# Macaron block: half feed-forward, multi-head self-attention, half feed-forward, with residuals

A Trainium2 kernel in raw Bass, and a series of changes to it. Each change is traced through the code, then its result is given.

The kernel keeps all 4096 rows of `x` in SBUF and works on them in eight blocks of 512: a gated FFN added with weight 0.5, multi-head attention, then the FFN again, each after a normalisation built from `bn_stats`. Queries and keys are split into three bf16 parts, stored to DRAM scratch and reloaded as stacks, so that one bf16 matmul sums all products of the parts. In attention the vector engine reduces each row's negated maximum, GpSimd splits it into three bf16 parts, the tensor engine transposes them through `ps_m`, and DMAs place them as three extra rows of `q_stack`, so that `scores_b` yields scores with the maximum already subtracted. The single bank `ps_m` is shared by `transpose_max` with `read_max` and by `transpose_o` with `write_rows`, in alternation over 32 units (16 groups, two halves). Each engine runs its own program, and counting semaphores such as `m_transposed`, `m_rows_ready`, `o_transposed` and `rows_written` order all of them.

## The inputs

The reference program's inputs, by name, type and shape:

~~~text
L0_attn_x: float32 [4, 1024, 128]
L0_attn_qkv_w: float32 [384, 128]
L0_attn_qkv_b: float32 [384]
L0_attn_out_w: float32 [128, 128]
L0_attn_out_b: float32 [128]
L0_ffn_w_gate: int32 [384, 128]
L0_ffn_w_up: int32 [384, 128]
L0_ffn_w_down: int32 [128, 384]
~~~

## The kernel

This version passes the check below.

~~~python
from contextlib import ExitStack
import concourse.bass as bass
from concourse import mybir
ALU = mybir.AluOpType
ACT = mybir.ActivationFunctionType
AX = mybir.AxisListType
F32 = mybir.dt.float32
BF16 = mybir.dt.bfloat16
I32 = mybir.dt.int32
P = 128
BATCH, SEQ, DIM = 4, 1024, 128
HEADS = 16
DH = DIM // HEADS
HID = 384
SCALE_INT8 = 1.0 / 127.0
SCALE_QK = float(DH) ** -0.5
EPS = 1e-5
ROWS = BATCH * SEQ
TILES = ROWS // P
BLK = 512
BT = BLK // P
NBLK = ROWS // BLK
CH = HID // P
GH = 4
BG = HEADS // GH
GROUPS = BATCH * BG
UQ = 512
KT = SEQ // P
STEPS = KT
LEAD = 3
O_STEP = 2
M_STEP = 6
PARTS = 3
QK_ROWS = PARTS * PARTS * DH
ALL_ROWS = QK_ROWS + PARTS
NBUF = 2
VW = 32
LOADS = 1 + PARTS
def past(count):
    return not isinstance(count, int) or count > 0
def run_blocks(eng, step, after_first=None, before_last=None):
    step(0, 0, 0)
    if after_first:
        after_first()
    step(1, 1, 0)
    with eng.Fori(1, NBLK // 2 - 1) as i:
        step(2 * i, 0, i)
        step(2 * i + 1, 1, i)
    if before_last:
        before_last()
    step(NBLK - 2, 0, NBLK // 2 - 1)
    step(NBLK - 1, 1, NBLK // 2 - 1)
def run_groups(eng, step):
    step(0, 0, 0)
    step(1, 1, 0)
    with eng.Fori(1, GROUPS // NBUF - 1) as i:
        for k in range(NBUF):
            step(i * NBUF + k, k, i)
    step(GROUPS - 2, 0, GROUPS // NBUF - 1)
    step(GROUPS - 1, 1, GROUPS // NBUF - 1)
def macaron(nc, x_in, wqkv_t, qk_b, v_b, wo_t, out_b, wg_t, wu_t, wd_t, out):
    with ExitStack() as ctx:
        def sb(name, shape, dt):
            return ctx.enter_context(nc.sbuf_tensor(name, shape, dt))
        def psum(name, shape):
            return ctx.enter_context(nc.psum_tensor(name, shape, F32))
        def sem(name):
            return ctx.enter_context(nc.semaphore(name))
        q_scr = nc.dram_tensor("q_parts_scratch", [GROUPS, PARTS, DH, GH, SEQ], BF16).ap()
        k_scr = nc.dram_tensor("k_parts_scratch", [GROUPS, PARTS, DH, GH, SEQ], BF16).ap()
        x = sb("x", [P, TILES, DIM], F32)
        stats = sb("stats", [P, TILES, 6], F32)
        mean = sb("mean", [P, TILES], F32)
        rstd = sb("rstd", [P, TILES], F32)
        ln_a = sb("ln_a", [P, TILES], F32)
        ln_b = sb("ln_b", [P, TILES], F32)
        ln_d = sb("ln_d", [P, TILES], F32)
        ln_c = sb("ln_c", [P, TILES], F32)
        eps = sb("eps", [P, 1], F32)
        xn = sb("xn", [P, 2, BT, DIM], F32)
        xT = sb("xT", [P, 2, BLK], F32)
        wi = sb("wi", [P, 3, HID], I32)
        w_gate = sb("w_gate", [P, HID], F32)
        w_up = sb("w_up", [P, HID], F32)
        w_down = sb("w_down", [P, CH, DIM], F32)
        w_qkv = sb("w_qkv", [P, 3 * DIM], F32)
        w_out = sb("w_out", [P, DIM], F32)
        b_qk = sb("b_qk", [P, 2], F32)
        b_v = sb("b_v", [P, 1], F32)
        b_out = sb("b_out", [P, DIM], F32)
        ident = sb("ident", [P, P], F32)
        ident_b = sb("ident_b", [P, P], BF16)
        silu = sb("silu", [P, CH, BLK], F32)
        hid = sb("hid", [P, 2, CH, BLK], F32)
        parts = sb("parts", [P, BATCH, 2, PARTS, SEQ], BF16)
        resid = sb("resid", [P, 2, 2, BLK], F32)
        v_all = sb("v_all", [P, GROUPS, KT, GH * DH], F32)
        v_stage = sb("v_stage", [P, NBUF, KT, GH, VW], F32)
        q_stack = sb("q_stack", [P, NBUF, GH, SEQ], BF16)
        k_stack = sb("k_stack", [P, NBUF, GH, SEQ], BF16)
        probs = sb("probs", [P, 2, GH, UQ], F32)
        nmax = sb("nmax", [P, 2, GH, BT], F32)
        zero = sb("zero", [P, 1], F32)
        m_res = sb("m_res", [P, GH, BT], F32)
        m_parts = sb("m_parts", [P, 2, GH, PARTS, BT], BF16)
        m_rows = sb("m_rows", [2 * PARTS * BT, 2, 2, P], BF16)
        o_sb = sb("o_sb", [P, UQ], F32)
        o_inv = sb("o_inv", [P, BT, GH], F32)
        att = (parts[:, 0:2].rearrange("p b t i r -> p (b t i r)").bitcast(F32)[:, 0:ROWS]
               .rearrange("p (g k e) -> p g k e", g=GROUPS, k=KT))
        att_stage = sb("att_stage", [P, 2, BT, DIM], F32)
        attT = sb("attT", [P, 2, BLK], F32)
        def block_part(b, par, t, i):
            return parts[:, bass.ds(b, 1), t, i, par * BLK:(par + 1) * BLK].rearrange("p o r -> p (o r)")
        ps_a = [psum(f"ps_a{h}", [P, 2, 512]) for h in range(2)]
        ps_b = [psum(f"ps_b{h}", [P, 512]) for h in range(2)]
        ps_o = psum("ps_o", [P, 512])
        ps_m = psum("ps_m", [P, 512])
        gate_bank = [ps_a[0][:, 0, :], ps_a[1][:, 0, :], ps_b[0][:, :]]
        up_bank = [ps_a[0][:, 1, :], ps_a[1][:, 1, :], ps_b[1][:, :]]
        q_bank = [ps_a[0][:, 0, :], ps_a[0][:, 1, :]]
        k_bank = [ps_a[1][:, 0, :], ps_a[1][:, 1, :]]
        v_bank = [ps_b[0][:, :], ps_b[1][:, :]]
        m_psum = ps_m[:, :].bitcast(BF16)[0:2 * PARTS * BT, 0:2 * P]
        o_psum = ps_m[:, :].rearrange("p (q h c) -> p q h c", q=BT, h=GH)
        x_loaded = [sem(f"x_loaded{i}") for i in range(2)]
        ffn_w_loaded = sem("ffn_w_loaded")
        attn_w_loaded = sem("attn_w_loaded")
        consts_set = sem("consts_set")
        zeroed = sem("zeroed")
        weights_ready = sem("weights_ready")
        stats_done = sem("stats_done")
        ln_chain = sem("ln_chain")
        var_ready = sem("var_ready")
        std_ready = sem("std_ready")
        xn_ready = sem("xn_ready")
        xT_done = sem("xT_done")
        xT_copied = sem("xT_copied")
        gate_done = sem("gate_done")
        up_done = sem("up_done")
        silu_done = sem("silu_done")
        hid_done = sem("hid_done")
        down_done = sem("down_done")
        res_done = sem("res_done")
        q_done = sem("q_done")
        k_done = sem("k_done")
        v_done = sem("v_done")
        v_copied = sem("v_copied")
        hi_done = sem("hi_done")
        resid_done = sem("resid_done")
        q_mid_done = sem("q_mid_done")
        k_mid_done = sem("k_mid_done")
        q_low_done = sem("q_low_done")
        k_low_done = sem("k_low_done")
        stored = sem("stored")
        qk_loaded = [sem(f"qk_loaded{i}") for i in range(NBUF)]
        v_staged = sem("v_staged")
        a_ready = sem("a_ready")
        max_done = sem("max_done")
        split_chain = sem("split_chain")
        m_split = sem("m_split")
        m_transposed = sem("m_transposed")
        m_rows_ready = sem("m_rows_ready")
        m_loaded = [sem(f"m_loaded{i}") for i in range(2)]
        s_ready = sem("s_ready")
        exp_done = sem("exp_done")
        pv_done = sem("pv_done")
        o_copied = sem("o_copied")
        o_transposed = sem("o_transposed")
        inv_done = sem("inv_done")
        rows_written = sem("rows_written")
        bias_added = sem("bias_added")
        staged = sem("staged")
        attT_done = sem("attT_done")
        attT_copied = sem("attT_copied")
        proj_done = sem("proj_done")
        proj_added = sem("proj_added")
        out_stored = sem("out_stored")
        block = ctx.enter_context(nc.Block())
        @block.sync
        def _(sp):
            x_t = x_in.rearrange("(t p) d -> p t d", p=P)
            for b in range(BATCH):
                sp.dma_start(x[:, KT * b:KT * (b + 1), :],
                             x_t[:, KT * b:KT * (b + 1), :]).then_inc(x_loaded[min(b, 1)], 16)
            def store(b):
                for t, scr, ready in ((0, q_scr, q_low_done), (1, k_scr, k_low_done)):
                    sp.wait_ge(ready, 2 * b + 2)
                    for i in range(PARTS):
                        dst = scr[bass.ds(BG * b, BG), i].rearrange("g d h t -> g (d h) t")
                        sp.dma_start(dst, parts[:, bass.ds(b, 1), t, i, :].rearrange("p o r -> p (o r)"))\
                            .then_inc(stored, 16)
            def load_stacks(g, c):
                k_parts = k_scr[bass.ds(g, 1)].rearrange("o i d h t -> o (i d) (h t)")
                sp.dma_start(k_stack[0:QK_ROWS, c, :, :],
                             k_parts.broadcast_to((PARTS, PARTS * DH, GH * SEQ))).then_inc(qk_loaded[c], 16)
                for i in range(PARTS):
                    lo = i * PARTS * DH
                    q_part = q_scr[bass.ds(g, 1), i].rearrange("o d h t -> o d (h t)")
                    sp.dma_start(q_stack[lo:lo + PARTS * DH, c, :, :],
                                 q_part.broadcast_to((PARTS, DH, GH * SEQ))).then_inc(qk_loaded[c], 16)
            store(0)
            sp.wait_ge(stored, 16 * 2 * PARTS)
            sp.wait_ge(zeroed, 1)
            load_stacks(0, 0)
            with sp.Fori(1, BATCH) as b:
                store(b)
            sp.wait_ge(stored, 16 * 2 * PARTS * BATCH)
            load_stacks(1, 1)
            def load_max(v, half, c):
                sp.wait_ge(m_rows_ready, v + 1)
                for h in range(GH):
                    dst = q_stack[QK_ROWS:ALL_ROWS, c, h, half * UQ:(half + 1) * UQ]
                    lo = h % 2 * PARTS * BT
                    sp.dma_start(dst.rearrange("i (t q) -> i t q", t=BT),
                                 m_rows[lo:lo + PARTS * BT, half, h // 2, :]).then_inc(m_loaded[half], 16)
            load_max(0, 0, 0)
            def group(g, c, i):
                load_max(2 * g + 1, 1, c)
                if not (isinstance(g, int) and g == GROUPS - 1):
                    load_max(2 * g + 2, 0, 1 - c)
                if not (isinstance(g, int) and g + NBUF >= GROUPS):
                    sp.wait_ge(s_ready, GH * STEPS * 2 * (g + 1))
                    load_stacks(g + NBUF, c)
            run_groups(sp, group)
            out_t = out.rearrange("(t p) d -> p t d", p=P)
            def write(n, par, b):
                sp.wait_ge(res_done, NBLK + n + 1)
                sp.dma_start(out_t[:, bass.ds(BT * n, BT), :],
                             x[:, bass.ds(BT * n, BT), :]).then_inc(out_stored, 16)
            run_blocks(sp, write)
            sp.wait_ge(out_stored, 16 * NBLK)
        @block.gpsimd
        def _(pool):
            pool.memset(ident[:], 0.0).then_inc(split_chain, 1)
            pool.memset(ident_b[:], 0.0).then_inc(split_chain, 1)
            pool.wait_ge(split_chain, 2)
            pool.affine_select(out=ident[:], in_=ident[:], compare_op=ALU.not_equal, fill=1.0, base=0,
                               pattern=[[-1, P]], channel_multiplier=1)
            pool.affine_select(out=ident_b[:], in_=ident_b[:], compare_op=ALU.not_equal, fill=1.0, base=0,
                               pattern=[[-1, P]], channel_multiplier=1).then_inc(consts_set, 1)
            pool.memset(v_stage[:], 0.0).then_inc(split_chain, 1)
            pool.wait_ge(split_chain, 3)
            pool.memset(v_stage[:, :, :, :, DH:DH + 1], 1.0)
            pool.memset(q_stack[:], 0.0)
            pool.memset(zero[:, :], 0.0)
            pool.memset(k_stack[:], 1.0).then_inc(zeroed, 1)
            def split_block(n, par, b):
                pool.wait_ge(resid_done, 2 * n + 2)
                pool.tensor_tensor(block_part(b, par, 1, 1), resid[:, par, 1, :],
                                   zero[:, :].broadcast_to((P, BLK)), ALU.add).then_inc(k_mid_done, 1)
                pool.wait_ge(k_mid_done, n + 1)
                pool.tensor_tensor(block_part(b, par, 1, 2), resid[:, par, 1, :], block_part(b, par, 1, 1),
                                   ALU.subtract).then_inc(k_low_done, 1)
            pool.wait_ge(zeroed, 1)
            run_blocks(pool, split_block)
            def stage_v(g, c):
                if past(g - NBUF + 1):
                    pool.wait_ge(pv_done, 2 * STEPS * (g - NBUF + 1))
                pool.tensor_tensor(v_stage[:, c, :, :, 0:DH],
                                   v_all[:, bass.ds(g, 1), :, :].rearrange("p o k (h d) -> p (o k) h d", h=GH),
                                   zero[:, :].unsqueeze(2).unsqueeze(3).broadcast_to((P, KT, GH, DH)),
                                   ALU.add).then_inc(v_staged, 1)
            def split_max(v, half):
                m, hi, mid, low = (nmax[:, half], m_parts[:, half, :, 0, :], m_parts[:, half, :, 1, :],
                                   m_parts[:, half, :, 2, :])
                pool.wait_ge(max_done, GH * BT * (v + 1))
                if past(v - 1):
                    pool.wait_ge(m_transposed, v - 1)
                z = zero[:, :].unsqueeze(2).broadcast_to((P, GH, BT))
                pool.tensor_tensor(hi, m, z, ALU.add).then_inc(split_chain, 1)
                pool.wait_ge(split_chain, 3 * v + 4)
                pool.tensor_tensor(m_res[:], m, hi, ALU.subtract).then_inc(split_chain, 1)
                pool.wait_ge(split_chain, 3 * v + 5)
                pool.tensor_tensor(mid, m_res[:], z, ALU.add).then_inc(split_chain, 1)
                pool.wait_ge(split_chain, 3 * v + 6)
                pool.tensor_tensor(low, m_res[:], mid, ALU.subtract).then_inc(m_split, 1)
            pool.wait_ge(v_copied, NBLK)
            stage_v(0, 0)
            split_max(0, 0)
            def group(g, c, i):
                last = isinstance(g, int) and g == GROUPS - 1
                if not last:
                    stage_v(g + 1, 1 - c)
                split_max(2 * g + 1, 1)
                if not last:
                    split_max(2 * g + 2, 0)
            pool.wait_ge(xn_ready, 2 * NBLK)
            pool.wait_ge(attn_w_loaded, 16 * 5)
            pool.tensor_tensor(x[:], x[:], b_out[:, :].unsqueeze(1).broadcast_to((P, TILES, DIM)),
                               ALU.add).then_inc(bias_added, 1)
            run_groups(pool, group)
        @block.scalar
        def _(act):
            act.dma_start(wi[:, 0, :], wg_t).then_inc(ffn_w_loaded, 16)
            act.dma_start(wi[:, 1, :], wu_t).then_inc(ffn_w_loaded, 16)
            act.dma_start(wi[:, 2, :].rearrange("p (c d) -> p c d", c=CH),
                          wd_t.rearrange("(c p) d -> p c d", p=P)).then_inc(ffn_w_loaded, 16)
            def load_attention_weights():
                act.dma_start(w_qkv[:, :], wqkv_t).then_inc(attn_w_loaded, 16)
                act.dma_start(w_out[:, :], wo_t).then_inc(attn_w_loaded, 16)
                act.dma_start(b_qk[:, :], qk_b).then_inc(attn_w_loaded, 16)
                act.dma_start(b_v[:, :], v_b.rearrange("(p o) -> p o", o=1)).then_inc(attn_w_loaded, 16)
                act.dma_start(b_out[:, :], out_b.rearrange("(o d) -> o d", o=1)
                              .broadcast_to((P, DIM))).then_inc(attn_w_loaded, 16)
            def std(k, lo, hi):
                act.wait_ge(var_ready, k + 1)
                act.activation(rstd[:, lo:hi], ln_a[:, lo:hi], ACT.Sqrt, bias=eps[:, 0:1]).then_inc(std_ready, 1)
            def copy_xT(L, par):
                act.wait_ge(xT_done, L + 1)
                act.copy(xT[:, par, :], ps_m[:, :]).then_inc(xT_copied, 1)
            def ffn(f0, l0, after_first=None):
                def step(n, par, b):
                    f = f0 + n
                    for c in range(CH):
                        if c == CH - 1 and not (isinstance(n, int) and n == NBLK - 1):
                            copy_xT(l0 + n + 1, 1 - par)
                        act.wait_ge(gate_done, CH * f + c + 1)
                        if past(CH * f + c + 1 - CH):
                            act.wait_ge(hid_done, CH * f + c + 1 - CH)
                        act.activation(silu[:, c, :], gate_bank[c], ACT.Silu).then_inc(silu_done, 1)
                run_blocks(act, step, after_first)
            std(0, 0, KT)
            copy_xT(0, 0)
            load_attention_weights()
            ffn(0, 0, lambda: std(1, KT, TILES))
            std(2, 0, TILES - BT)
            copy_xT(NBLK, 0)
            std(3, TILES - BT, TILES)
            def qkv_step(n, par, b):
                for t, bank, done in ((0, q_bank[par], q_done), (1, k_bank[par], k_done)):
                    act.wait_ge(done, n + 1)
                    act.activation(block_part(b, par, t, 0), bank, ACT.Identity,
                                   bias=b_qk[:, t:t + 1]).then_inc(hi_done, 1)
                if not (isinstance(n, int) and n == NBLK - 1):
                    copy_xT(NBLK + n + 1, 1 - par)
                v_dst = v_all[:, bass.ds(BG * b, BG), par * BT:(par + 1) * BT, :].rearrange("p g t e -> p t g e")
                act.wait_ge(v_done, n + 1)
                act.copy(v_dst, v_bank[par].rearrange("p (t g e) -> p t g e", t=BT, g=BG)).then_inc(v_copied, 1)
            act.wait_ge(attn_w_loaded, 16 * 5)
            run_blocks(act, qkv_step)
            def unit(u, half):
                for s in range(STEPS):
                    g = STEPS * u + s
                    if s == 1 and past(u):
                        copy_o(u - 1)
                    for h in range(GH):
                        act.wait_ge(s_ready, GH * g + h + 1)
                        if h == 0 and past(g - 1):
                            act.wait_ge(pv_done, g - 1)
                        act.activation(probs[:, s % 2, h, :], ps_b[h % 2][:, :], ACT.Exp,
                                       scale=SCALE_QK).then_inc(exp_done, 1)
            def copy_o(u):
                act.wait_ge(pv_done, STEPS * (u + 1))
                if past(u):
                    act.wait_ge(o_transposed, u)
                act.copy(o_sb[:, :], ps_o[:, :]).then_inc(o_copied, 1)
            for half in range(2):
                unit(half, half)
            with act.Fori(1, GROUPS) as g:
                for half in range(2):
                    unit(2 * g + half, half)
            copy_o(2 * GROUPS - 1)
            def stage(n, par, b):
                if past(n - 1):
                    act.wait_ge(attT_done, n - 1)
                act.copy(att_stage[:, par, :, :].rearrange("p t (g e) -> p t g e", g=BG),
                         att[:, bass.ds(BG * b, BG), par * BT:(par + 1) * BT, :]
                         .rearrange("p g t e -> p t g e")).then_inc(staged, 1)
            def proj_step(n, par, b):
                if not (isinstance(n, int) and n == NBLK - 1):
                    stage(n + 1, 1 - par, b + par)
                act.wait_ge(attT_done, n + 1)
                if past(n - 1):
                    act.wait_ge(proj_done, n - 1)
                act.activation(attT[:, par, :], ps_b[par][:, :], ACT.Identity,
                               bias=b_v[:, 0:1]).then_inc(attT_copied, 1)
            act.wait_ge(rows_written, 2 * GROUPS)
            stage(0, 0, 0)
            run_blocks(act, proj_step)
            std(4, 0, TILES - 2 * BT)
            copy_xT(2 * NBLK, 0)
            std(5, TILES - 2 * BT, TILES)
            ffn(NBLK, 2 * NBLK)
        @block.vector
        def _(dve):
            dve.memset(eps[:, :], EPS).then_inc(consts_set, 1)
            chain = [0]
            def link(ins):
                chain[0] += 1
                ins.then_inc(ln_chain, 1)
                dve.wait_ge(ln_chain, chain[0])
            def variance(lo, hi):
                t = slice(lo, hi)
                mean_e, ss_e, mean_o, ss_o = stats[:, t, 1], stats[:, t, 2], stats[:, t, 4], stats[:, t, 5]
                dve.tensor_tensor(ln_c[:, t], ss_e, ss_o, ALU.add)
                dve.tensor_tensor(ln_d[:, t], mean_e, mean_o, ALU.add)
                link(dve.tensor_tensor(ln_a[:, t], mean_e, mean_o, ALU.subtract))
                dve.tensor_scalar(mean[:, t], ln_d[:, t], 0.5, None, ALU.mult)
                link(dve.scalar_tensor_tensor(ln_b[:, t], ln_a[:, t], 0.25, ln_a[:, t], ALU.mult, ALU.mult))
                dve.scalar_tensor_tensor(ln_a[:, t], ln_c[:, t], 1.0 / DIM, ln_b[:, t], ALU.mult,
                                         ALU.add).then_inc(var_ready, 1)
            def inverse(k, lo, hi):
                dve.wait_ge(std_ready, k + 1)
                link(dve.reciprocal(rstd[:, lo:hi], rstd[:, lo:hi]))
            def norm(n, L, par):
                if past(L - 1):
                    dve.wait_ge(xT_done, L - 1)
                for j in range(BT):
                    t = BT * n + j
                    ins = dve.tensor_scalar(xn[:, par, j, :],
                                            x[:, bass.ds(t, 1), :].rearrange("p o d -> p (o d)"),
                                            mean[:, bass.ds(t, 1)], rstd[:, bass.ds(t, 1)],
                                            ALU.subtract, ALU.mult)
                ins.then_inc(xn_ready, 1)
            def block_stats(n):
                for j in range(BT):
                    t = BT * n + j
                    ins = dve.bn_stats(stats[:, bass.ds(t, 1), :].rearrange("p o s -> p (o s)"),
                                       x[:, bass.ds(t, 1), :].rearrange("p o d -> p (o d)"))
                return ins
            def ffn(f0, l0, with_stats):
                def residual(n):
                    f = f0 + n
                    rows = x[:, bass.ds(BT * n, BT), :].rearrange("p t d -> p (t d)")
                    dve.wait_ge(down_done, f + 1)
                    dve.scalar_tensor_tensor(rows, ps_o[:, :], 0.5, rows, ALU.mult, ALU.add).then_inc(res_done, 1)
                    if with_stats:
                        dve.wait_ge(res_done, f + 1)
                        block_stats(n).then_inc(stats_done, 1)
                def step(n, par, b):
                    f = f0 + n
                    for c in range(CH):
                        dve.wait_ge(silu_done, CH * f + c + 1)
                        dve.wait_ge(up_done, CH * f + c + 1)
                        dve.tensor_tensor(hid[:, par, c, :], up_bank[c], silu[:, c, :],
                                          ALU.mult).then_inc(hid_done, 1)
                        if c == 0 and past(n):
                            residual(n - 1)
                    if f0 == 0 and isinstance(n, int) and n == 0:
                        inverse(1, KT, TILES)
                    if not (isinstance(n, int) and n >= NBLK - 2):
                        norm(n + 2, l0 + n + 2, par)
                return step, residual
            def x_stats(first, blocks):
                for n in blocks:
                    ins = block_stats(n)
                link(ins)
            dve.wait_ge(x_loaded[0], 16)
            x_stats(0, range(2))
            variance(0, KT)
            dve.wait_ge(ffn_w_loaded, 16 * 3)
            dve.tensor_scalar(w_gate[:, :], wi[:, 0, :], SCALE_INT8, None, ALU.mult)
            dve.tensor_scalar(w_up[:, :], wi[:, 1, :], SCALE_INT8, None, ALU.mult)
            dve.tensor_scalar(w_down[:, :, :].rearrange("p c d -> p (c d)"), wi[:, 2, :], SCALE_INT8, None,
                              ALU.mult).then_inc(weights_ready, 1)
            inverse(0, 0, KT)
            norm(0, 0, 0)
            norm(1, 1, 1)
            dve.wait_ge(x_loaded[1], 16 * (BATCH - 1))
            x_stats(1, range(2, NBLK))
            variance(KT, TILES)
            step, residual = ffn(0, 0, True)
            run_blocks(dve, step)
            dve.wait_ge(stats_done, NBLK - 1)
            variance(0, TILES - BT)
            inverse(2, 0, TILES - BT)
            norm(0, NBLK, 0)
            residual(NBLK - 1)
            dve.wait_ge(stats_done, NBLK)
            variance(TILES - BT, TILES)
            inverse(3, TILES - BT, TILES)
            norm(1, NBLK + 1, 1)
            def qkv_step(n, par, b):
                for t, bank in ((0, q_bank[par]), (1, k_bank[par])):
                    dve.wait_ge(hi_done, 2 * n + t + 1)
                    if t == 1 and past(n - 1):
                        dve.wait_ge(k_low_done, n - 1)
                    dve.scalar_tensor_tensor(resid[:, par, t, :], bank, b_qk[:, t:t + 1],
                                             block_part(b, par, t, 0), ALU.add,
                                             ALU.subtract).then_inc(resid_done, 1)
                dve.wait_ge(resid_done, 2 * n + 1)
                dve.tensor_copy(block_part(b, par, 0, 1), resid[:, par, 0, :]).then_inc(q_mid_done, 1)
                if not (isinstance(n, int) and n >= NBLK - 2):
                    norm(n + 2, NBLK + n + 2, par)
                dve.wait_ge(q_mid_done, n + 1)
                dve.tensor_tensor(block_part(b, par, 0, 2), resid[:, par, 0, :], block_part(b, par, 0, 1),
                                  ALU.subtract).then_inc(q_low_done, 1)
            dve.wait_ge(attn_w_loaded, 16 * 5)
            run_blocks(dve, qkv_step)
            def maxima(v, half, s):
                if s == 0 and past(v - 1):
                    dve.wait_ge(m_split, v - 1)
                for j in range(2):
                    h, t = 2 * (s % 2) + j, s // 2
                    dve.wait_ge(a_ready, 2 * (STEPS * v + s) + j + 1)
                    dve.tensor_reduce(nmax[:, half, h, t:t + 1], ps_a[j][:, :, :], AX.XY, ALU.max,
                                      negate=True).then_inc(max_done, 1)
            def read_max(v, v_group, v_half):
                dve.wait_ge(m_transposed, v + 1)
                if past(v_group):
                    dve.wait_ge(m_loaded[v_half], 16 * GH * v_group)
                dve.tensor_copy(m_rows[:, v_half, :, :].rearrange("p h q -> p (h q)"), m_psum).then_inc(m_rows_ready, 1)
            def write_rows(w, w_group, w_half):
                dve.wait_ge(o_transposed, w + 1)
                dve.reciprocal(o_inv[:, :, :], o_psum[:, :, :, DH]).then_inc(inv_done, 1)
                dve.wait_ge(inv_done, w + 1)
                dst = att[:, bass.ds(w_group, 1), w_half * BT:(w_half + 1) * BT, :]
                dve.tensor_tensor(dst.rearrange("p o q (h e) -> p (o q) h e", h=GH), o_psum[:, :, :, 0:DH],
                                  o_inv[:, :, :].unsqueeze(3).broadcast_to((P, BT, GH, DH)),
                                  ALU.mult).then_inc(rows_written, 1)
            for s in range(STEPS):
                maxima(0, 0, s)
            for s in range(LEAD):
                maxima(1, 1, s)
            read_max(0, 0, 0)
            def group(g):
                last = isinstance(g, int) and g == GROUPS - 1
                for half in range(2):
                    u = 2 * g + half
                    for s in range(STEPS):
                        if s + LEAD < STEPS:
                            if not (last and half == 1):
                                maxima(u + 1, 1 - half, s + LEAD)
                        elif not last:
                            maxima(u + 2, half, s + LEAD - STEPS)
                        if s == O_STEP and not (isinstance(g, int) and u == 0):
                            write_rows(u - 1, g + half - 1, 1 - half)
                        if s == M_STEP and not (last and half == 1):
                            read_max(u + 1, g + half, 1 - half)
            group(0)
            with dve.Fori(1, GROUPS - 1) as g:
                group(g)
            group(GROUPS - 1)
            write_rows(2 * GROUPS - 1, GROUPS - 1, 1)
            def proj_step(n, par, b):
                rows = x[:, bass.ds(BT * n, BT), :].rearrange("p t d -> p (t d)")
                dve.wait_ge(proj_done, n + 1)
                dve.tensor_tensor(rows, ps_a[par][:, 0, :], rows, ALU.add).then_inc(proj_added, 1)
                dve.wait_ge(proj_added, n + 1)
                block_stats(n).then_inc(stats_done, 1)
            def first_variance():
                dve.wait_ge(stats_done, 2 * NBLK - 2)
                variance(0, TILES - 2 * BT)
            dve.wait_ge(bias_added, 1)
            run_blocks(dve, proj_step, before_last=first_variance)
            inverse(4, 0, TILES - 2 * BT)
            norm(0, 2 * NBLK, 0)
            norm(1, 2 * NBLK + 1, 1)
            dve.wait_ge(stats_done, 2 * NBLK)
            variance(TILES - 2 * BT, TILES)
            inverse(5, TILES - 2 * BT, TILES)
            step, residual = ffn(NBLK, 2 * NBLK, False)
            run_blocks(dve, step)
            residual(NBLK - 1)
        @block.tensor
        def _(pe):
            def transpose_xn(L, par):
                pe.wait_ge(xn_ready, L + 1)
                if past(L):
                    pe.wait_ge(xT_copied, L)
                for j in range(BT):
                    mm = pe.transpose(ps_m[:, j * P:(j + 1) * P], xn[:, par, j, :], ident[:, :])
                mm.then_inc(xT_done, 1)
            def ffn(f0, l0):
                def hidden(n, par, c):
                    f = f0 + n
                    free = CH * f + c + 1 - CH
                    if c == 0:
                        pe.wait_ge(xT_copied, l0 + n + 1)
                    if past(free):
                        pe.wait_ge(silu_done, free)
                    pe.matmul(gate_bank[c], w_gate[:, c * P:(c + 1) * P], xT[:, par, :],
                              start=True, stop=True).then_inc(gate_done, 1)
                    if past(free):
                        pe.wait_ge(hid_done, free)
                    pe.matmul(up_bank[c], w_up[:, c * P:(c + 1) * P], xT[:, par, :],
                              start=True, stop=True).then_inc(up_done, 1)
                def down(n, par):
                    f = f0 + n
                    pe.wait_ge(hid_done, CH * (f + 1))
                    if past(f):
                        pe.wait_ge(res_done, f)
                    for j in range(BT):
                        for c in range(CH):
                            mm = pe.matmul(ps_o[:, j * P:(j + 1) * P], hid[:, par, c, j * P:(j + 1) * P],
                                           w_down[:, c, :], start=(c == 0), stop=(c == CH - 1))
                    mm.then_inc(down_done, 1)
                def step(n, par, b):
                    hidden(n, par, 0)
                    if past(n):
                        down(n - 1, 1 - par)
                    hidden(n, par, 1)
                    if not (isinstance(n, int) and n == NBLK - 1):
                        transpose_xn(l0 + n + 1, 1 - par)
                    hidden(n, par, 2)
                run_blocks(pe, step)
                down(NBLK - 1, 1)
            pe.wait_ge(consts_set, 2)
            transpose_xn(0, 0)
            pe.wait_ge(weights_ready, 1)
            ffn(0, 0)
            transpose_xn(NBLK, 0)
            def qkv_step(n, par, b):
                pe.wait_ge(xT_copied, NBLK + n + 1)
                if past(n - 1):
                    pe.wait_ge(resid_done, 2 * (n - 1))
                pe.matmul(q_bank[par], w_qkv[:, 0:DIM], xT[:, par, :], start=True, stop=True).then_inc(q_done, 1)
                pe.matmul(k_bank[par], w_qkv[:, DIM:2 * DIM], xT[:, par, :],
                          start=True, stop=True).then_inc(k_done, 1)
                if not (isinstance(n, int) and n == NBLK - 1):
                    transpose_xn(NBLK + n + 1, 1 - par)
                if past(n - 1):
                    pe.wait_ge(v_copied, n - 1)
                for j in range(BT):
                    mm = pe.matmul(v_bank[par][:, j * P:(j + 1) * P], xT[:, par, j * P:(j + 1) * P],
                                   w_qkv[:, 2 * DIM:3 * DIM], start=True, stop=True)
                mm.then_inc(v_done, 1)
            pe.wait_ge(attn_w_loaded, 16 * 5)
            run_blocks(pe, qkv_step)
            def scores_a(v, c, half, s, j, kh):
                h, q0 = 2 * (s % 2) + j, half * UQ + s // 2 * P
                index = 2 * (STEPS * v + s) + j
                if kh == 0 and past(index - 1):
                    pe.wait_ge(max_done, index - 1)
                mm = pe.matmul(ps_a[j][:, kh, :], q_stack[0:QK_ROWS, c, h, q0:q0 + P],
                               k_stack[0:QK_ROWS, c, h, kh * 512:(kh + 1) * 512], start=True, stop=True)
                if kh == 1:
                    mm.then_inc(a_ready, 1)
            def scores_b(u, c, half, s, h):
                index = GH * (STEPS * u + s) + h
                if past(index - 1):
                    pe.wait_ge(exp_done, index - 1)
                pe.matmul(ps_b[h % 2][:, :], k_stack[0:ALL_ROWS, c, h, s * P:(s + 1) * P],
                          q_stack[0:ALL_ROWS, c, h, half * UQ:(half + 1) * UQ],
                          start=True, stop=True).then_inc(s_ready, 1)
            def pv(u, g, c, s):
                pe.wait_ge(exp_done, GH * (STEPS * u + s + 1))
                if s == 0:
                    pe.wait_ge(v_staged, g + 1)
                    if past(u):
                        pe.wait_ge(o_copied, u)
                for h in range(GH):
                    mm = pe.matmul(ps_o[VW * h:VW * (h + 1), :], v_stage[:, c, s, h, :], probs[:, s % 2, h, :],
                                   start=(s == 0), stop=(s == STEPS - 1))
                mm.then_inc(pv_done, 1)
            def transpose_o(w):
                pe.wait_ge(o_copied, w + 1)
                if isinstance(w, int) and w == 2 * GROUPS - 1:
                    pe.wait_ge(rows_written, w)
                else:
                    pe.wait_ge(m_rows_ready, w + 2)
                for t in range(BT):
                    mm = pe.transpose(ps_m[:, t * P:(t + 1) * P], o_sb[:, t * P:(t + 1) * P], ident[:, :])
                mm.then_inc(o_transposed, 1)
            def transpose_max(v, v_half):
                pe.wait_ge(m_split, v + 1)
                if past(v - 1):
                    pe.wait_ge(rows_written, v - 1)
                for j in range(2):
                    mm = pe.transpose(m_psum[:, j * P:(j + 1) * P],
                                      m_parts[:, v_half, 2 * j:2 * j + 2].rearrange("p h i t -> p (h i t)"),
                                      ident_b[:, :])
                mm.then_inc(m_transposed, 1)
            pe.wait_ge(resid_done, 2 * NBLK)
            pe.wait_ge(qk_loaded[0], 16 * LOADS)
            for n in range(STEPS + LEAD):
                for j in range(2):
                    for kh in range(2):
                        scores_a(n // STEPS, 0, n // STEPS, n % STEPS, j, kh)
            transpose_max(0, 0)
            pe.wait_ge(v_copied, NBLK)
            def group(g, c, turn):
                last = isinstance(g, int) and g == GROUPS - 1
                for half in range(2):
                    u = 2 * g + half
                    for s in range(STEPS):
                        n = s + LEAD
                        if n < STEPS:
                            v, v_c, v_half, exists = u + 1, (c + half) % NBUF, 1 - half, not (last and half == 1)
                        else:
                            v, v_c, v_half, exists = u + 2, 1 - c, half, not last
                        if n == STEPS and half == 0 and not last:
                            pe.wait_ge(qk_loaded[1 - c], 16 * LOADS * (turn + (1 if c == 0 else 2)))
                        if s == 0:
                            pe.wait_ge(m_loaded[half], 16 * GH * (g + 1))
                        def rows_max(j, kh):
                            if exists:
                                scores_a(v, v_c, v_half, n % STEPS, j, kh)
                        scores_b(u, c, half, s, 0)
                        rows_max(0, 0)
                        scores_b(u, c, half, s, 1)
                        rows_max(0, 1)
                        rows_max(1, 0)
                        scores_b(u, c, half, s, 2)
                        rows_max(1, 1)
                        scores_b(u, c, half, s, 3)
                        if s > 0:
                            pv(u, g, c, s - 1)
                        elif half == 1:
                            pv(u - 1, g, c, STEPS - 1)
                        elif not (isinstance(g, int) and g == 0):
                            pv(u - 1, g - 1, 1 - c, STEPS - 1)
                        if s == O_STEP and not (isinstance(g, int) and u == 0):
                            transpose_o(u - 1)
                        if s == M_STEP and not (last and half == 1):
                            transpose_max(u + 1, 1 - half)
            run_groups(pe, group)
            pv(2 * GROUPS - 1, GROUPS - 1, 1, STEPS - 1)
            transpose_o(2 * GROUPS - 1)
            def transpose_att(n, par):
                pe.wait_ge(staged, n + 1)
                if past(n - 1):
                    pe.wait_ge(attT_copied, n - 1)
                for j in range(BT):
                    mm = pe.transpose(ps_b[par][:, j * P:(j + 1) * P], att_stage[:, par, j, :], ident[:, :])
                mm.then_inc(attT_done, 1)
            def proj_step(n, par, b):
                if not (isinstance(n, int) and n == NBLK - 1):
                    transpose_att(n + 1, 1 - par)
                pe.wait_ge(attT_copied, n + 1)
                if past(n - 1):
                    pe.wait_ge(proj_added, n - 1)
                for j in range(BT):
                    mm = pe.matmul(ps_a[par][:, 0, j * P:(j + 1) * P], attT[:, par, j * P:(j + 1) * P], w_out[:, :],
                                   start=True, stop=True)
                mm.then_inc(proj_done, 1)
            pe.wait_ge(rows_written, 2 * GROUPS)
            transpose_att(0, 0)
            run_blocks(pe, proj_step)
            transpose_xn(2 * NBLK, 0)
            pe.wait_ge(proj_added, NBLK)
            ffn(NBLK, 2 * NBLK)
def kernel(L0_attn_x, L0_attn_qkv_w, L0_attn_qkv_b, L0_attn_out_w, L0_attn_out_b, L0_ffn_w_gate, L0_ffn_w_up,
           L0_ffn_w_down):
    import numpy as np
    import concourse.bacc as bacc
    from concourse.bass_utils import run_bass_kernel_spmd as run
    w_qk = np.asarray(L0_attn_qkv_w)[:2 * DIM].reshape(2, BG, GH, DH, DIM).transpose(0, 1, 3, 2, 4)
    w_all = np.concatenate([w_qk.reshape(2 * DIM, DIM), np.asarray(L0_attn_qkv_w)[2 * DIM:]])
    b_qk = np.asarray(L0_attn_qkv_b)[:2 * DIM].reshape(2, BG, GH, DH).transpose(0, 1, 3, 2)
    arrays = {
        "x_in": np.ascontiguousarray(L0_attn_x).reshape(ROWS, DIM),
        "wqkv_t": np.ascontiguousarray(w_all.T),
        "qk_b": np.ascontiguousarray(b_qk.reshape(2, DIM).T),
        "v_b": np.ascontiguousarray(np.asarray(L0_attn_qkv_b)[2 * DIM:]),
        "wo_t": np.ascontiguousarray(np.asarray(L0_attn_out_w).T),
        "out_b": np.ascontiguousarray(L0_attn_out_b),
        "wg_t": np.ascontiguousarray(np.asarray(L0_ffn_w_gate).T),
        "wu_t": np.ascontiguousarray(np.asarray(L0_ffn_w_up).T),
        "wd_t": np.ascontiguousarray(np.asarray(L0_ffn_w_down).T),
    }
    nc = bacc.Bacc("TRN2", target_bir_lowering=False, num_devices=1)
    args = [nc.dram_tensor(name, a.shape, mybir.dt.from_np(a.dtype), kind="ExternalInput").ap()
            for name, a in arrays.items()]
    out = nc.dram_tensor("out", (ROWS, DIM), F32, kind="ExternalOutput").ap()
    macaron(nc, *args, out)
    r = run(nc, [arrays], core_ids=[0])
    return r.results[0]["out"].reshape(BATCH, SEQ, DIM)
~~~

## The check

Each version is built for the chip and then run in the instruction-level simulator with its race detector on. The run must end, and the outputs must be finite and agree with the reference within bounds. A version can fail by a data race (a PSUM bank conflict among them), a semaphore race, a deadlock, NaN or inf, wrong values, a read of memory that it has not written, or a refusal by the build. The simulator fills memory that was never written with NaN and refuses most reads of bytes that still belong to an earlier tile.

## Change 1, to the kernel above

This one passes the check and is taken as given; a later change starts from it.

~~~diff
--- before.py
+++ after.py
@@ -500,7 +500,7 @@
                 dve.wait_ge(m_transposed, v + 1)
                 if past(v_group):
                     dve.wait_ge(m_loaded[v_half], 16 * GH * v_group)
-                dve.tensor_copy(m_rows[:, v_half, :, :].rearrange("p h q -> p (h q)"), m_psum).then_inc(m_rows_ready, 1)
+                dve.tensor_copy(m_rows[:, v_half, :], m_psum).then_inc(m_rows_ready, 1)
             def write_rows(w, w_group, w_half):
                 dve.wait_ge(o_transposed, w + 1)
                 dve.reciprocal(o_inv[:, :, :], o_psum[:, :, :, DH]).then_inc(inv_done, 1)
~~~

## Change 2, on top of change 1

~~~diff
--- before.py
+++ after.py
@@ -103,7 +103,7 @@
         zero = sb("zero", [P, 1], F32)
         m_res = sb("m_res", [P, GH, BT], F32)
         m_parts = sb("m_parts", [P, 2, GH, PARTS, BT], BF16)
-        m_rows = sb("m_rows", [2 * PARTS * BT, 2, 2, P], BF16)
+        m_rows = sb("m_rows", [GH * PARTS * BT, 2, P], BF16)
         o_sb = sb("o_sb", [P, UQ], F32)
         o_inv = sb("o_inv", [P, BT, GH], F32)
         att = (parts[:, 0:2].rearrange("p b t i r -> p (b t i r)").bitcast(F32)[:, 0:ROWS]
@@ -121,7 +121,7 @@
         q_bank = [ps_a[0][:, 0, :], ps_a[0][:, 1, :]]
         k_bank = [ps_a[1][:, 0, :], ps_a[1][:, 1, :]]
         v_bank = [ps_b[0][:, :], ps_b[1][:, :]]
-        m_psum = ps_m[:, :].bitcast(BF16)[0:2 * PARTS * BT, 0:2 * P]
+        m_psum = ps_m[:, :].bitcast(BF16)[0:GH * PARTS * BT, 0:P]
         o_psum = ps_m[:, :].rearrange("p (q h c) -> p q h c", q=BT, h=GH)
         x_loaded = [sem(f"x_loaded{i}") for i in range(2)]
         ffn_w_loaded = sem("ffn_w_loaded")
@@ -211,9 +211,9 @@
                 sp.wait_ge(m_rows_ready, v + 1)
                 for h in range(GH):
                     dst = q_stack[QK_ROWS:ALL_ROWS, c, h, half * UQ:(half + 1) * UQ]
-                    lo = h % 2 * PARTS * BT
+                    lo = h * PARTS * BT
                     sp.dma_start(dst.rearrange("i (t q) -> i t q", t=BT),
-                                 m_rows[lo:lo + PARTS * BT, half, h // 2, :]).then_inc(m_loaded[half], 16)
+                                 m_rows[lo:lo + PARTS * BT, half, :]).then_inc(m_loaded[half], 16)
             load_max(0, 0, 0)
             def group(g, c, i):
                 load_max(2 * g + 1, 1, c)
@@ -657,11 +657,8 @@
                 pe.wait_ge(m_split, v + 1)
                 if past(v - 1):
                     pe.wait_ge(rows_written, v - 1)
-                for j in range(2):
-                    mm = pe.transpose(m_psum[:, j * P:(j + 1) * P],
-                                      m_parts[:, v_half, 2 * j:2 * j + 2].rearrange("p h i t -> p (h i t)"),
-                                      ident_b[:, :])
-                mm.then_inc(m_transposed, 1)
+                pe.transpose(m_psum, m_parts[:, v_half].rearrange("p h i t -> p (h i t)"),
+                             ident_b[:, :]).then_inc(m_transposed, 1)
             pe.wait_ge(resid_done, 2 * NBLK)
             pe.wait_ge(qk_loaded[0], 16 * LOADS)
             for n in range(STEPS + LEAD):
~~~

All four heads' maxima are now transposed by one `pe.transpose` into 48 rows of `m_psum`, and `m_rows` and `load_max` are laid out to match. Two things are to be checked: whether rows `lo` to `lo + PARTS * BT` of `m_rows` hold head `h` in the order `load_max` expects, and whether the `read_max` copy has equal shapes on both sides.

`m_parts[:, v_half]` read as `p (h i t)` has 4 * 3 * 4 = 48 columns on 128 partitions, so its transpose is 48 by 128, the shape of `m_psum`. Row `h * 12 + i * 4 + t` holds part `i` of query tile `t` of head `h`. `load_max` takes 12 rows from `lo = h * PARTS * BT` and views its destination as `i t q`, 3 by 4 by 128, so rows and order agree. A bf16 transpose writes PSUM in pairs of elements; 128 unit-step columns from column 0 make whole words, so each element keeps its address.

The copy in `read_max` goes from `m_psum`, 48 by 128, to `m_rows[:, v_half, :]`, also 48 by 128.

The 48 rows reach a second quadrant of the `ps_m` bank, and the existing waits are not tied to a quadrant: `transpose_max` waits, from `v` = 2 on, for `rows_written`, `transpose_o` for `m_rows_ready` or, at the end, `rows_written`. The one transpose carries one `m_transposed` increment per `v`, the count that `read_max` and `split_max` use.

Verdict: it passes the check.

Result: the version passed the check.

## Change 3, to the kernel above

~~~diff
--- before.py
+++ after.py
@@ -646,6 +646,8 @@
                 mm.then_inc(pv_done, 1)
             def transpose_o(w):
                 pe.wait_ge(o_copied, w + 1)
+                if not (isinstance(w, int) and w == 2 * GROUPS - 1):
+                    pe.wait_ge(exp_done, GH * (STEPS * (w + 1) + O_STEP + 1))
                 if isinstance(w, int) and w == 2 * GROUPS - 1:
                     pe.wait_ge(rows_written, w)
                 else:
@@ -655,6 +657,8 @@
                 mm.then_inc(o_transposed, 1)
             def transpose_max(v, v_half):
                 pe.wait_ge(m_split, v + 1)
+                if past(v):
+                    pe.wait_ge(exp_done, GH * (STEPS * (v - 1) + M_STEP + 1))
                 if past(v - 1):
                     pe.wait_ge(rows_written, v - 1)
                 for j in range(2):
@@ -665,6 +669,8 @@
             pe.wait_ge(resid_done, 2 * NBLK)
             pe.wait_ge(qk_loaded[0], 16 * LOADS)
             for n in range(STEPS + LEAD):
+                if n == STEPS + 1:
+                    transpose_max(0, 0)
                 for j in range(2):
                     for kh in range(2):
                         scores_a(n // STEPS, 0, n // STEPS, n % STEPS, j, kh)
~~~

The change adds `exp_done` waits to `transpose_o` and `transpose_max` and inserts a `transpose_max(0, 0)` call inside the opening `scores_a` loop. Two things are to be checked: whether each `exp_done` threshold is reachable from the `scores_b` calls issued before it, and whether `m_transposed` counts exactly one transpose per `v` for `read_max` and `split_max`.

At step `s` of unit `u` the four `scores_b` calls stand before either transpose, so `s_ready` can reach 4 * (8u + s + 1). `transpose_o(u - 1)` at step 2 waits for `exp_done` 4 * (8u + 3), and `transpose_max(u + 1)` at step 6 for 4 * (8u + 7), exactly those counts. The exponentials of step `s` also need `pv_done` 8u + s - 1, and the `pv` call already issued brings 8u + s. The thresholds are reachable.

The loop calls `transpose_max(0, 0)` at `n == STEPS + 1`, and the call after the loop remains. Both pass on `m_split` 1, and the first alone raises `m_transposed` to 1. `read_max(0, 0, 0)` follows `maxima(1, 1, 2)`, which ends on `a_ready` 22 from the loop's last `scores_a`; its own wait for `m_transposed` 1 is by then met.

Its `tensor_copy` can therefore read `m_psum` while the second call's transposes write the same rows of `ps_m`. No wait orders the two, and the PSUM page of the Trainium skill says that the hardware does not arbitrate such a pair.

Verdict: it fails with a data race.

Result: the version failed with a data race.

~~~text
PsumBankConflict: PSUM bank conflict (core 0): DVE READ(ps_m) and the earlier PE WRITE(ps_m) both use PSUM bank 7, partitions 0-31, and nothing orders them: the earlier instruction is PE instruction #304 and engine DVE is only synchronized with PE instructions through #302. Two engines may not access one 2048-byte PSUM bank within the same 32-partition quadrant at the same time, reads included and whether or not their bytes overlap (here partitions 0-23 on PE and 0-23 on DVE): the bank is one single-ported RAM per partition and the hardware does not arbitrate. On trn2 the NEFF runs to completion and NRT reports TRAINIUM_NC_ERROR_TYPE_PSUM_COLLISION (NRT_EXEC_COMPLETED_WITH_ERR, code 1004), a colliding read can return corrupted data and a colliding Activation or DVE write is mostly dropped; measured for every pairing of a PE write, an Activation read or write and a DVE read or write in one block, clean across quadrants and across banks. Order the two with a semaphore wait, or put them on different banks. (neuron-cc's scheduler fences such pairs, in a pass concourse does not run; Tile serializes the accesses to each PSUM bank.)
[cut]
~~~

## Change 4, to the kernel above

~~~diff
--- before.py
+++ after.py
@@ -655,6 +655,8 @@
                 mm.then_inc(o_transposed, 1)
             def transpose_max(v, v_half):
                 pe.wait_ge(m_split, v + 1)
+                if past(v):
+                    pe.wait_ge(exp_done, GH * (STEPS * (v - 1) + M_STEP + 1))
                 if past(v - 1):
                     pe.wait_ge(rows_written, v - 1)
                 for j in range(2):
@@ -665,10 +667,11 @@
             pe.wait_ge(resid_done, 2 * NBLK)
             pe.wait_ge(qk_loaded[0], 16 * LOADS)
             for n in range(STEPS + LEAD):
+                if n == STEPS + 1:
+                    transpose_max(0, 0)
                 for j in range(2):
                     for kh in range(2):
                         scores_a(n // STEPS, 0, n // STEPS, n % STEPS, j, kh)
-            transpose_max(0, 0)
             pe.wait_ge(v_copied, NBLK)
             def group(g, c, turn):
                 last = isinstance(g, int) and g == GROUPS - 1
~~~

The first `transpose_max(0, 0)` moves from after the opening `scores_a` loop to inside it, and later `transpose_max` calls also wait on `exp_done`. Two things are to be checked: whether `m_split` can reach 1 with only the `scores_a` calls issued by then, and whether each `exp_done` threshold is covered by `scores_b` calls already issued.

`split_max(0, 0)` waits for `max_done` `GH * BT` = 16. Before `n == STEPS + 1` the loop has issued steps 0 to 8, so `a_ready` can reach 18. The eight `maxima(0, 0, s)` calls need `a_ready` up to 16 and raise `max_done` to 16. Of GpSimd's earlier waits on other engines, `resid_done` 16 has been passed by the tensor engine before the loop, and `v_copied` 8 rests on the QKV matmuls, all issued earlier. `m_split` reaches 1 without a later `scores_a`. The tensor engine has also passed `xT_copied` 16, so the scalar engine's reads of `ps_m` are over.

`transpose_max(u + 1)` stands at step 6 of unit `u`, after that step's four `scores_b`, so `s_ready` can reach 4 * (8u + 7). Its `exp_done` threshold, 4 * (8 * (v - 1) + 7) with `v = u + 1`, is the same number. The exponentials of step 6 need `pv_done` 8u + 5, and `pv(u, g, c, 5)`, issued just before, brings 8u + 6.

One call in the loop and one in each of units 0 to 30 make 32 increments of `m_transposed`, one per `v`, so `read_max` and `split_max` keep their counts. The next write to `ps_m`, `transpose_max(1, 1)` at step 6 of unit 0, still follows the wait for `m_loaded[0]` 64 at step 0, which needs `read_max(0, 0, 0)` to have finished.

Verdict: it passes the check.

Result: the version passed the check.
